# A change to a kernel

A Trainium2 kernel in raw Bass. Each change is traced through the code before it is run; then its result is given, and at the end why.

## The inputs

From the reference program:

~~~python
kernel_name = 'mk_dlrm_tower_d1_rec_r8_01dc1e'
~~~

The reference program's inputs, by name, type and shape:

~~~text
dense_ctx: float32 [1024, 16]
ids: int32 [1024, 32]
tbl_0: float32 [125000, 16]
tbl_1: float32 [1250, 16]
tbl_2: float32 [1000, 16]
tbl_3: float32 [125000, 16]
tbl_4: float32 [125000, 16]
tbl_5: float32 [1250, 16]
tbl_6: float32 [12500, 16]
tbl_7: float32 [1250, 16]
tbl_8: float32 [1000, 16]
tbl_9: float32 [1000, 16]
tbl_10: float32 [1250, 16]
tbl_11: float32 [125000, 16]
tbl_12: float32 [1250, 16]
tbl_13: float32 [12500, 16]
tbl_14: float32 [1250, 16]
tbl_15: float32 [1250, 16]
tbl_16: float32 [1000, 16]
tbl_17: float32 [1000, 16]
tbl_18: float32 [12500, 16]
tbl_19: float32 [125000, 16]
tbl_20: float32 [125000, 16]
tbl_21: float32 [1250, 16]
tbl_22: float32 [125000, 16]
tbl_23: float32 [125000, 16]
tbl_24: float32 [12500, 16]
tbl_25: float32 [125000, 16]
tbl_26: float32 [125000, 16]
tbl_27: float32 [125000, 16]
tbl_28: float32 [12500, 16]
tbl_29: float32 [125000, 16]
tbl_30: float32 [12500, 16]
tbl_31: float32 [1000, 16]
W_top1: float32 [272, 512]
b_top1: float32 [512]
W_top2: float32 [512, 256]
b_top2: float32 [256]
W_top3: float32 [256, 1]
L0_rec_W0: float32 [128, 1024]
L0_rec_b0: float32 [128]
L0_rec_W1: float32 [128, 2048]
L0_rec_b1: float32 [128]
L0_rec_W2: float32 [128, 2048]
L0_rec_b2: float32 [128]
~~~

## The kernel

This version passes the check below. Lines that stand in the diff are not repeated here, as marked.

~~~python
from contextlib import ExitStack
import concourse.bass as bass
from concourse import mybir
ALU = mybir.AluOpType
ACT = mybir.ActivationFunctionType
F32 = mybir.dt.float32
F32R = mybir.dt.float32r
I32 = mybir.dt.int32
U32 = mybir.dt.uint32
P = 128
FIELDS = 32
EMBED = 16
HALF = 64
QUAD = 4
COLS = QUAD * P
TILES_PER_BLOCK = EMBED // QUAD
ITEM = 2
GROUP = 4
CHUNKS = FIELDS * HALF // P
GROUPS = CHUNKS // GROUP
ITEMS = CHUNKS // ITEM
XROWS = FIELDS + FIELDS // 2
DENSE = 16
TOP1, TOP2 = 512, 256
def number(t):
    return TILES_PER_BLOCK * t[0] + t[1]
def after(t, n):
# ... lines 28 to 74 stand in the diff
    BLOCKS = batch // P
# ... lines 76 to 82 stand in the diff
        def ps(name, shape):
# ... lines 84 to 97 stand in the diff
        bias1 = sb("bias1", [P, 1])
        bias_sum = sb("bias_sum", [P, 2])
        neg_bias = sb("neg_bias", [P, 2])
        bias_all = sb("bias_all", [P, 2])
        bt1 = sb("bt1", [P, TOP1 // P])
        bt2 = sb("bt2", [P, TOP2 // P])
# ... lines 104 to 126 stand in the diff
        h0 = [ps(f"h0_{p}", [P, COLS]) for p in range(2)]
        h1 = ps("h1", [P, COLS])
        xT = ps("xT", [P, COLS])
        prep = [bank[:, :].rearrange("p (a b) -> p a b", b=P) for bank in y2]
        s_ids = sem("s_ids")
        s_w0 = sem("s_w0")
        s_w1 = sem("s_w1")
        s_w2 = sem("s_w2")
# ... lines 135 to 164 stand in the diff
        s_sum1 = sem("s_sum1")
        s_sum2 = sem("s_sum2")
        s_fold = sem("s_fold")
        s_z = sem("s_z")
        s_top = sem("s_top")
        s_relu = sem("s_relu")
        s_row = sem("s_row")
        s_out = sem("s_out")
        flat = lambda ap: ap.rearrange("p a b -> p (a b)")
        w1_raw = flat(spread[0][:, 0:4, :])
        w2_raw = flat(spread[0][:, 4:8, :])
# ... lines 176 to 186 stand in the diff
            sp.dma_start(ids_sb[:, :, :], ids.rearrange("(n p) f -> p n f", p=P)).then_inc(s_ids, 16)
            sp.dma_start(w0_raw, w0[:, :]).then_inc(s_w0, 16)
# ... lines 189 to 207 stand in the diff
                                         [[COLS, FIELDS], [GROUP * COLS, GROUP], [1, COLS]])
                                 ).then_inc(s_shifted, 16)
                sp.dma_start(shifted_tail[:, :], x[FIELDS // 2:XROWS, :]).then_inc(s_shifted, 16)
# ... lines 211 to 236 stand in the diff
                             y_rows[n][0:1, :]).then_inc(s_out, 16)
            sp.wait_ge(s_out, 32)
        @block.gpsimd
        def _(pool):
            pool.memset(ident[:, :], 0.0).then_inc(s_ones, 1)
            pool.wait_ge(s_ones, 1)
            pool.affine_select(out=ident[:, :], in_=ident[:, :], compare_op=ALU.not_equal, fill=1.0,
                               base=0, pattern=[[-1, P]], channel_multiplier=1).then_inc(s_ident, 1)
            pool.wait_ge(s_ids, 16)
            def next_ids(b):
# ... lines 247 to 279 stand in the diff
            with pool.Fori(0, BLOCKS - 2) as i:
                for k in range(START, START + TILES_PER_BLOCK):
                    slot((i, k))
            for k in range(START, 2 * TILES_PER_BLOCK + 1):
                slot((BLOCKS - 2, k))
        @block.tensor
        def _(pe):
            def turn(n, chunks, rows, source):
                if n >= 2:
                    pe.wait_ge(s_stored, n - 1)
                for c in range(chunks):
                    last = pe.transpose(prep[n % 2][0:rows, c, :], source(c), ident[:, :])
                last.then_inc(s_turned, 1)
            pe.wait_ge(s_ident, 1)
            pe.wait_ge(s_sym, 6)
            turn(0, GROUP, P, lambda c: w0_dist[:, P * c:P * (c + 1)])
            turn(1, 1, FIELDS, lambda c: w0_dist[:, P * GROUP:P * GROUP + FIELDS])
            pe.wait_ge(s_w1, 32)
            for g in range(GROUPS):
                turn(2 + g, GROUP, P, lambda c: w1_raw[:, P * (GROUP * g + c):P * (GROUP * g + c + 1)])
# ... lines 300 to 368 stand in the diff
                for k in range(START, START + TILES_PER_BLOCK):
                    slot((i, k))
# ... lines 371 to 378 stand in the diff
                for m in range(TOP1 // P):
                    if step >= len(banks):
                        pe.wait_ge(s_relu, step - len(banks) + 1)
                    bank = banks[step % len(banks)]
                    cols = slice(P * m, P * (m + 1))
                    pe.matmul(bank[:, :], wt1[:, 0, cols], z_kept[:, rows], start=True, stop=False)
                    pe.matmul(bank[:, :], wt1[:, 1, cols], z_last[:, rows], start=False, stop=False)
                    pe.matmul(bank[:, :], wt1_dense[:, cols], denseT[:, rows],
                              start=False, stop=True).then_inc(s_top, 1)
                    step += 1
            for n in range(2):
                pe.wait_ge(s_relu, TOP1 // P * (n + 1))
                for m in range(TOP2 // P):
                    pe.wait_ge(s_relu, step - len(banks) + 1)
                    bank = banks[step % len(banks)]
                    for c in range(TOP1 // P):
                        last = pe.matmul(bank[:, :], wt2[:, c, P * m:P * (m + 1)],
                                         hidden1[:, TOP1 // P * n + c, :], start=(c == 0), stop=(c == TOP1 // P - 1))
                    last.then_inc(s_top, 1)
                    step += 1
            for n in range(2):
                pe.wait_ge(s_relu, 2 * TOP1 // P + TOP2 // P * (n + 1))
                for c in range(TOP2 // P):
                    last = pe.matmul(y2[n][0:1, :], wt3[:, c:c + 1],
                                     hidden2[:, TOP2 // P * n + c, :], start=(c == 0), stop=(c == TOP2 // P - 1))
                last.then_inc(s_top, 1)
        @block.scalar
        def _(act):
            act.wait_ge(s_biases, 5 * 16)
# ... lines 408 to 416 stand in the diff
                act.copy(xrows[:, :], xT[0:XROWS, :]).then_inc(s_xrows, 1)
            def go_on(h, y, half, bias, s_h):
                lanes = slice(half * HALF, half * HALF + HALF)
                for to in (slice(0, HALF), slice(HALF, P)):
# ... lines 421 to 450 stand in the diff
                for k in range(START, START + TILES_PER_BLOCK):
                    slot((i, k))
# ... lines 453 to 459 stand in the diff
                    act.wait_ge(s_top, step + 1)
                    act.activation(hidden1[:, TOP1 // P * n + m, :], banks[step % len(banks)][:, :], ACT.Relu,
                                   bias=bt1[:, m:m + 1]).then_inc(s_relu, 1)
                    step += 1
            for n in range(2):
                for m in range(TOP2 // P):
                    act.wait_ge(s_top, step + 1)
                    act.activation(hidden2[:, TOP2 // P * n + m, :], banks[step % len(banks)][:, :], ACT.Relu,
                                   bias=bt2[:, m:m + 1]).then_inc(s_relu, 1)
                    step += 1
            for n in range(2):
                act.wait_ge(s_top, step + 1)
                act.copy(y_rows[n][0:1, :],
                         y2[n][0:1, :]).then_inc(s_row, 1)
                step += 1
        @block.vector
        def _(dve):
            wide = w0_wide.rearrange("p (f g) -> p f g", g=2 * FIELDS)
            raw = w0_raw.rearrange("p (f g) -> p f g", g=FIELDS)
            dve.wait_ge(s_w0, 16)
            for n in range(2):
                dve.tensor_tensor(wide[:, :, FIELDS * n:FIELDS * (n + 1)], raw, raw.rearrange("p f g -> p g f"),
                                  ALU.add).then_inc(s_sym, 1)
            dve.wait_ge(s_sym, 2)
            def diagonal(ap, width, start, count):
                return bass.AP(ap.tensor, ap.offset + start, [list(ap.ap[0]), [width + 1, count]])
            H = FIELDS // 2
            dve.tensor_copy(w0_dist[:, FIELDS:FIELDS * H].rearrange("p (d f) -> p d f", f=FIELDS),
                            bass.AP(w0_wide.tensor, w0_wide.offset + 1,
                                    [list(w0_wide.ap[0]), [1, H - 1], [2 * FIELDS + 1, FIELDS]])).then_inc(s_sym, 1)
            dve.tensor_copy(w0_dist[:, 0:FIELDS], diagonal(w0_raw, FIELDS, 0, FIELDS)).then_inc(s_sym, 1)
            dve.tensor_copy(w0_dist[:, FIELDS * H:FIELDS * H + H],
# ... lines 492 to 515 stand in the diff
            dve.tensor_scalar(neg_bias[:, :], bias_all[:, :], -1.0, None, ALU.mult).then_inc(s_neg, 1)
            dve.tensor_scalar(bias_sum[:, :], bias_all[:, :], float(EMBED), None, ALU.mult).then_inc(s_neg, 1)
            dve.wait_ge(s_neg, 2)
            dve.wait_ge(s_stored, PREP_GROUPS)
# ... lines 520 to 529 stand in the diff
                    return
                x = shifted if layer == 0 else spread[t[1] % 2]
                b = (xT, h0[t[1] % 2], h1)[layer]
                if layer == 1:
                    if n == 0:
                        dve.wait_ge(s_h0, number(t) + 1)
                    if n % (GROUP // ITEM) == 0:
# ... lines 537 to 553 stand in the diff
                                      ALU.max).then_inc(s_sum, 1)
                else:
                    dve.wait_ge(s_sum, number(t))
# ... lines 557 to 596 stand in the diff
                for k in range(START, START + TILES_PER_BLOCK):
                    slot((i, k))
            for k in range(START, TILES_PER_BLOCK + 1):
                slot((BLOCKS - 1, k))
            sum2((BLOCKS - 1, TILES_PER_BLOCK - 1))
TABLES = FIELDS
def kernel(**inputs):
    import numpy as np
    import concourse.bacc as bacc
    from concourse.bass_utils import run_bass_kernel_spmd
    nc = bacc.Bacc("TRN2", target_bir_lowering=False, num_devices=1)
    arrays = {}
    def dram(name):
        a = np.ascontiguousarray(inputs[name])
        arrays["in_" + name] = a
        return nc.dram_tensor("in_" + name, a.shape, mybir.dt.from_np(a.dtype), kind="ExternalInput").ap()
    batch = inputs["ids"].shape[0]
    tiles = batch // P * TILES_PER_BLOCK
    tables = [dram(f"tbl_{f}") for f in range(TABLES)]
    xcols = nc.dram_tensor("xcols", (tiles, XROWS, COLS), F32, kind="Internal").ap()
    out = nc.dram_tensor("out", (batch, 1), F32, kind="ExternalOutput").ap()
    dlrm_tower(nc, dram("dense_ctx"), dram("ids"), tables, dram("W_top1"), dram("b_top1"),
               dram("W_top2"), dram("b_top2"), dram("W_top3"), dram("L0_rec_W0"), dram("L0_rec_b0"),
               dram("L0_rec_W1"), dram("L0_rec_b1"), dram("L0_rec_W2"), dram("L0_rec_b2"), xcols, out)
    result = run_bass_kernel_spmd(nc, [arrays], core_ids=[0])
    return result.results[0]["out"]
~~~

## The check

Each version is built for the chip and then run in the instruction-level simulator with its race detector on. The run must end, and the outputs must be finite and agree with the reference within bounds. A version can fail by a data race, a semaphore race, a deadlock, NaN or inf, wrong values, a read of memory that it has not written, or a refusal by the build. The simulator fills memory that was never written with NaN and refuses most reads of bytes that still belong to an earlier tile.

## Change 1, to the kernel above

~~~diff
--- before.py
+++ after.py
@@ -28,47 +28,45 @@
     return (t[0], t[1] + n)
 def uses_of_parity(t):
     return TILES_PER_BLOCK // 2 * t[0] + t[1] // 2 + 1
-FIRST1 = 2
-WHERE0 = 3
-SLOT = [(1, j) for j in range(FIRST1)]
-for _j in range(ITEMS):
-    SLOT.append((2, _j))
-    if FIRST1 + _j < ITEMS:
-        SLOT.append((1, FIRST1 + _j))
-    if _j == WHERE0:
-        SLOT += [(0, 0), (0, 1), (0, 2)]
+TAIL = (0, -1)
+SLOT = [(1, 0), (1, 1), (2, 0), (1, 2), (2, 1), (1, 3), TAIL, (0, 0), (2, 2), (1, 4), (0, 1),
+        (2, 3), (1, 5), (2, 4), (1, 6), (2, 5), (1, 7), (2, 6), (2, 7)]
 START = 2
-TAIL = (0, 2)
-WHOLE, SPLIT = 0, 1
-KIND = {0: WHOLE, 1: WHOLE, 2: SPLIT}
-RING = {WHOLE: 5, SPLIT: 4}
-RAW_RING = 2
+WHOLE, BY_POOL, BY_DVE = range(3)
+SPLIT = (BY_POOL, BY_DVE)
+RING = (4, 4, 2)
+RAW_RING = (None, 2, 1)
+LOOKUPS_AFTER = (0, 1, 2, 1, 1, 2, 1)
+def kind_of(item):
+    if item[0] == 1:
+        return WHOLE
+    return BY_DVE if item[0] == 0 or item == (2, 6) else BY_POOL
 def slot_items(n, tiles):
     tile = {0: n + 1, 1: n, 2: n - 1}
     return [x for x in SLOT if 0 <= tile[x[0]] < tiles]
-def kind_items(items, kind):
-    return [x for x in items if KIND[x[0]] == kind and x != TAIL]
+def of_kind(items, kind):
+    return [x for x in items if x != TAIL and kind_of(x) == kind]
 class Plan:
     def __init__(self, tiles):
         self.tiles = tiles
-        self.steady = [len(kind_items(SLOT, kind)) for kind in (WHOLE, SPLIT)]
-        for kind in (WHOLE, SPLIT):
-            assert TILES_PER_BLOCK * self.steady[kind] % RING[kind] == 0
+        self.steady = [len(of_kind(SLOT, kind)) for kind in (WHOLE, *SPLIT)]
+        assert all(TILES_PER_BLOCK * n % ring == 0 for n, ring in zip(self.steady, RING))
+        assert all(TILES_PER_BLOCK * self.steady[kind] % RAW_RING[kind] == 0 for kind in SPLIT)
     def items(self, s):
         return slot_items(number(s), self.tiles) if isinstance(s[0], int) else SLOT
     def before(self, kind, n):
-        return sum(len(kind_items(slot_items(m, self.tiles), kind)) for m in range(-1, n))
+        return sum(len(of_kind(slot_items(m, self.tiles), kind)) for m in range(-1, n))
     def entry(self, s, item):
-        kind = KIND[item[0]]
-        rank = kind_items(self.items(s), kind).index(item)
+        kind = kind_of(item)
+        rank = of_kind(self.items(s), kind).index(item)
         if isinstance(s[0], int):
             return self.before(kind, number(s)) + rank
         return TILES_PER_BLOCK * self.steady[kind] * s[0] + self.before(kind, s[1]) + rank
     def place(self, s, item, ring):
-        kind = KIND[item[0]]
+        kind = kind_of(item)
         if isinstance(s[0], int):
-            return self.entry(s, item) % ring
-        return (self.before(kind, s[1]) + kind_items(SLOT, kind).index(item)) % ring
+            return self.entry(s, item) % ring[kind]
+        return (self.before(kind, s[1]) + of_kind(SLOT, kind).index(item)) % ring[kind]
 def dlrm_tower(nc, dense_ctx, ids, tables, w_top1, b_top1, w_top2, b_top2, w_top3,
                w0, b0, w1, b1, w2, b2, xcols, out):
     batch = ids.shape[0]
@@ -76,7 +74,7 @@
     TILES = BLOCKS * TILES_PER_BLOCK
     assert len(tables) == FIELDS
     plan = Plan(TILES)
-    LAST1, LAST2 = (1, ITEMS - 1), (2, ITEMS - 1)
+    LAST0, LAST1, LAST2 = (0, GROUP // ITEM - 1), (1, ITEMS - 1), (2, ITEMS - 1)
     with ExitStack() as ctx:
         def sb(name, shape, dt=F32):
             return ctx.enter_context(nc.sbuf_tensor(name, shape, dt))
@@ -84,14 +82,12 @@
             return ctx.enter_context(nc.psum_tensor(name, shape, F32))
         def sem(name):
             return ctx.enter_context(nc.semaphore(name))
-        w0T = sb("w0T", [P, GROUP, P])
+        w0T_high = sb("w0T_high", [P, GROUP, P], F32R)
+        w0T_low = sb("w0T_low", [P, GROUP, P], F32R)
         w0T_tail = sb("w0T_tail", [FIELDS, P])
         w1T = sb("w1T", [P, CHUNKS, P])
         w2T_high = sb("w2T_high", [P, CHUNKS, P], F32R)
         w2T_low = sb("w2T_low", [P, CHUNKS, P], F32R)
-        wt1 = sb("wt1", [P, 2, TOP1])
-        wt1_dense = sb("wt1_dense", [DENSE, TOP1])
-        wt2 = sb("wt2", [P, TOP1 // P, TOP2])
         wt3 = sb("wt3", [P, TOP2 // P])
         ident = sb("ident", [P, P])
         bias0 = sb("bias0", [P, 1])
@@ -104,23 +100,24 @@
         ids_sb = sb("ids_sb", [P, BLOCKS, FIELDS], I32)
         ids_now = sb("ids_now", [P, FIELDS], I32)
         looked_up = sb("looked_up", [P, FIELDS, EMBED])
-        emb = sb("emb", [P, EMBED, GROUP, FIELDS])
+        emb = sb("emb", [P, FIELDS, EMBED])
+        four_times = sb("four_times", [P, QUAD, GROUP, FIELDS])
         xrows = sb("xrows", [XROWS, COLS])
         shifted = sb("shifted", [P, GROUP, COLS])
         shifted_tail = sb("shifted_tail", [FIELDS, COLS])
         spread = [sb(f"spread{p}", [P, CHUNKS, COLS]) for p in range(2)]
         prod = [sb(f"prod{r}", [P, ITEM, COLS]) for r in range(RING[WHOLE])]
         prod_tail = sb("prod_tail", [FIELDS, COLS])
-        unsplit = [sb(f"unsplit{r}", [P, ITEM, COLS]) for r in range(RAW_RING)]
-        high = [sb(f"high{r}", [P, ITEM, COLS], F32R) for r in range(RING[SPLIT])]
-        low = [sb(f"low{r}", [P, ITEM, COLS], F32R) for r in range(RING[SPLIT])]
+        unsplit = [None] + [[sb(f"unsplit{kind}{r}", [P, ITEM, COLS]) for r in range(RAW_RING[kind])]
+                            for kind in SPLIT]
+        high = [None] + [[sb(f"high{kind}{r}", [P, ITEM, COLS], F32R) for r in range(RING[kind])]
+                         for kind in SPLIT]
+        low = [None] + [[sb(f"low{kind}{r}", [P, ITEM, COLS], F32R) for r in range(RING[kind])]
+                        for kind in SPLIT]
         acc_kept = sb("acc_kept", [P, COLS])
         acc_last = sb("acc_last", [P, COLS])
-        fold_kept = sb("fold_kept", [P, COLS // 2])
-        fold_last = sb("fold_last", [P, COLS // 2])
         z_kept = sb("z_kept", [P, batch])
         z_last = sb("z_last", [P, batch])
-        denseT = sb("denseT", [DENSE, batch])
         y0 = ps("y0", [P, COLS])
         y1 = ps("y1", [P, COLS])
         y2 = [ps(f"y2_{p}", [P, COLS]) for p in range(2)]
@@ -135,30 +132,31 @@
         s_dense = sem("s_dense")
         s_biases = sem("s_biases")
         s_top_w = sem("s_top_w")
+        s_top_b = sem("s_top_b")
         s_ones = sem("s_ones")
         s_ident = sem("s_ident")
         s_neg = sem("s_neg")
         s_sym = sem("s_sym")
         s_turned = sem("s_turned")
         s_stored = sem("s_stored")
-        s_w2_high = sem("s_w2_high")
+        s_w_high = sem("s_w_high")
+        s_denseT = sem("s_denseT")
         s_now = sem("s_now")
         s_block = sem("s_block")
         s_looked = sem("s_looked")
         s_emb = sem("s_emb")
+        s_four = sem("s_four")
         s_xT = sem("s_xT")
         s_xrows = sem("s_xrows")
         s_xcols = sem("s_xcols")
         s_shifted = sem("s_shifted")
         s_spread = [[sem(f"s_spread{p}{g}") for g in range(GROUPS)] for p in range(2)]
-        s_whole = sem("s_whole")
-        s_whole_used = sem("s_whole_used")
+        s_made = [sem(f"s_made{kind}") for kind in (WHOLE, *SPLIT)]
+        s_high = [None] + [sem(f"s_high{kind}") for kind in SPLIT]
+        s_low = [None] + [sem(f"s_low{kind}") for kind in SPLIT]
+        s_used = [sem(f"s_used{kind}") for kind in (WHOLE, *SPLIT)]
         s_tail = sem("s_tail")
         s_tail_used = sem("s_tail_used")
-        s_raw = sem("s_raw")
-        s_high = sem("s_high")
-        s_low = sem("s_low")
-        s_split_used = sem("s_split_used")
         s_h0 = sem("s_h0")
         s_h1 = sem("s_h1")
         s_sum0 = sem("s_sum0")
@@ -176,11 +174,15 @@
         w0_raw = flat(spread[0][:, 8:10, :])
         w0_wide = flat(spread[0][:, 10:14, :])
         w0_dist = flat(spread[0][:, 14:16, :])
-        dense_raw = shifted[:, 0, 0:BLOCKS * DENSE]
-        hidden1 = spread[0]
+        hidden1 = spread[0][:, 0:8, :]
+        wt1 = spread[0][:, 8:10, :]
+        wt2 = flat(spread[0][:, 10:12, :]).rearrange("p (c n) -> p c n", n=TOP2)
+        wt1_dense = spread[0][0:DENSE, 12, :]
+        denseT = flat(spread[0][0:DENSE, 13:15, :])
+        dense_raw = spread[0][:, 15, 0:BLOCKS * DENSE]
         hidden2 = spread[1]
         y_rows = [acc_kept, acc_last]
-        PREP_GROUPS = 2 + 2 * GROUPS + 2
+        PREP_GROUPS = 2 + 2 * GROUPS
         block = ctx.enter_context(nc.Block())
         @block.sync
         def _(sp):
@@ -189,19 +191,22 @@
             sp.dma_start(w1_raw[0:HALF, :], w1[HALF:P, :]).then_inc(s_w1, 16)
             sp.dma_start(w1_raw[HALF:P, :], w1[0:HALF, :]).then_inc(s_w1, 16)
             sp.dma_start(w2_raw, w2[:, :]).then_inc(s_w2, 16)
-            sp.dma_start(dense_raw.rearrange("p (n c) -> p n c", c=DENSE),
-                         dense_ctx.rearrange("(n p) c -> p n c", p=P)).then_inc(s_dense, 16)
             for to, of in ((bias0[HALF:P, :], b0[HALF:P]), (bias1[0:HALF, :], b1[HALF:P]),
                            (bias_all[0:HALF, 0:1], b0[0:HALF]), (bias_all[HALF:P, 0:1], b1[0:HALF]),
                            (bias_all[:, 1:2], b2)):
                 sp.dma_start(to, of.rearrange("(p a) -> p a", a=1)).then_inc(s_biases, 16)
             def load_factors(t):
+                stored, shifted_read = 16 * (number(t) + 1), None
+                if not (isinstance(t[0], int) and number(t) == 0):
+                    shifted_read = plan.entry(after(t, -2), LAST0) + 1
+                if not isinstance(t[0], int):
+                    stored, shifted_read = sp.snap(stored), sp.snap(shifted_read)
                 sp.wait_ge(s_xrows, number(t) + 1)
                 sp.dma_start(xcols[number(t)], xrows[:, :]).then_inc(s_xcols, 16)
-                sp.wait_ge(s_xcols, 16 * (number(t) + 1))
+                sp.wait_ge(s_xcols, stored)
                 x = xcols[number(t)]
-                if not (isinstance(t[0], int) and number(t) == 0):
-                    sp.wait_ge(s_tail, number(t))
+                if shifted_read is not None:
+                    sp.wait_ge(s_made[kind_of(LAST0)], shifted_read)
                 for j in range(GROUP):
                     sp.dma_start(shifted[FIELDS * j:FIELDS * (j + 1), :, :],
                                  bass.AP(x.tensor, x.offset + j * COLS,
@@ -211,26 +216,30 @@
                 k = t[1]
                 for g in range(GROUPS):
                     if not (isinstance(t[0], int) and number(t) < 2):
-                        sp.wait_ge(s_raw, plan.entry(after(t, -1), (2, GROUP // ITEM * (g + 1) - 1)) + 1)
+                        item = (2, GROUP // ITEM * (g + 1) - 1)
+                        sp.wait_ge(s_made[kind_of(item)], plan.entry(after(t, -1), item) + 1)
                     for half in range(2):
                         sp.dma_start(spread[k % 2][HALF * half:HALF * (half + 1), GROUP * g:GROUP * (g + 1), :],
                                      bass.AP(x.tensor, x.offset + (2 * GROUP * g + half) * COLS,
                                              [[0, HALF], [2 * COLS, GROUP], [1, COLS]])
                                      ).then_inc(s_spread[k % 2][g], 16)
+            sp.dma_start(wt3[:, :], w_top3.rearrange("(c p) n -> p (c n)", p=P), allow_slow_non_contiguous=True).then_inc(s_top_b, 16)
+            sp.dma_start(bt1[:, :], b_top1.rearrange("(c p) -> p c", p=P), allow_slow_non_contiguous=True).then_inc(s_top_b, 16)
+            sp.dma_start(bt2[:, :], b_top2.rearrange("(c p) -> p c", p=P), allow_slow_non_contiguous=True).then_inc(s_top_b, 16)
             sp.wait_ge(s_stored, PREP_GROUPS)
             load_factors((0, 0))
             load_factors((0, 1))
-            sp.dma_start(wt1[:, :, :], w_top1[0:2 * P, :].rearrange("(c p) n -> p c n", p=P)).then_inc(s_top_w, 16)
-            sp.dma_start(wt1_dense[:, :], w_top1[2 * P:2 * P + DENSE, :]).then_inc(s_top_w, 16)
-            sp.dma_start(wt2[:, :, :], w_top2.rearrange("(c p) n -> p c n", p=P)).then_inc(s_top_w, 16)
-            sp.dma_start(wt3[:, :], w_top3.rearrange("(c p) n -> p (c n)", p=P), allow_slow_non_contiguous=True).then_inc(s_top_w, 16)
-            sp.dma_start(bt1[:, :], b_top1.rearrange("(c p) -> p c", p=P), allow_slow_non_contiguous=True).then_inc(s_top_w, 16)
-            sp.dma_start(bt2[:, :], b_top2.rearrange("(c p) -> p c", p=P), allow_slow_non_contiguous=True).then_inc(s_top_w, 16)
             load_factors((0, 2))
             with sp.Fori(0, BLOCKS - 1) as i:
                 for k in range(START, START + TILES_PER_BLOCK):
                     load_factors((i, k + 1))
             load_factors((BLOCKS - 1, START + 1))
+            sp.wait_ge(s_made[kind_of(LAST2)], plan.entry((BLOCKS - 1, TILES_PER_BLOCK - 1), LAST2) + 1)
+            sp.dma_start(dense_raw.rearrange("p (n c) -> p n c", c=DENSE),
+                         dense_ctx.rearrange("(n p) c -> p n c", p=P)).then_inc(s_dense, 16)
+            sp.dma_start(wt1, w_top1[0:2 * P, :].rearrange("(c p) n -> p c n", p=P)).then_inc(s_top_w, 16)
+            sp.dma_start(wt1_dense, w_top1[2 * P:2 * P + DENSE, :]).then_inc(s_top_w, 16)
+            sp.dma_start(wt2, w_top2.rearrange("(c p) n -> p c n", p=P)).then_inc(s_top_w, 16)
             for n in range(2):
                 sp.wait_ge(s_row, n + 1)
                 sp.dma_start(out.rearrange("b a -> a b")[:, TOP1 * n:TOP1 * (n + 1)],
@@ -247,33 +256,41 @@
                 pool.tensor_copy(ids_now[:, :], ids_sb[:, bass.ds(b, 1), :]).then_inc(s_now, 1)
                 pool.wait_ge(s_now, b + 1)
                 pool.sem_inc(s_block, 1)
+            def begin(b):
+                pool.wait_ge(s_looked, 16 * FIELDS * b)
+                pool.wait_ge(s_emb, b)
+                next_ids(b)
             def look_up(f):
                 pool.indirect_dma_start(
                     out=looked_up[:, f, :], out_offset=None, in_=tables[f][:, :],
                     in_offset=bass.IndirectOffsetOnAxis(ap=ids_now[:, f:f + 1].bitcast(U32), axis=0),
                 ).then_inc(s_looked, 16)
             def split_low(s, item):
-                e = plan.entry(s, item)
-                r = plan.place(s, item, RING[SPLIT])
-                pool.wait_ge(s_high, e + 1)
-                pool.tensor_tensor(low[r][:, :, :], unsplit[plan.place(s, item, RAW_RING)][:, :, :],
-                                   high[r][:, :, :].bitcast(F32), ALU.subtract).then_inc(s_low, 1)
+                e, kind = plan.entry(s, item), BY_POOL
+                pool.wait_ge(s_high[kind], e + 1)
+                r = plan.place(s, item, RING)
+                pool.tensor_tensor(low[kind][r][:, :, :], unsplit[kind][plan.place(s, item, RAW_RING)][:, :, :],
+                                   high[kind][r][:, :, :].bitcast(F32), ALU.subtract).then_inc(s_low[kind], 1)
             def slot(s):
-                items = plan.items(s)
-                quarter = (s[1] + 1) % TILES_PER_BLOCK
-                b = s[0] + (s[1] + 1) // TILES_PER_BLOCK + 1
-                look = not isinstance(b, int) or b < BLOCKS
-                if look and quarter == 0:
-                    pool.wait_ge(s_looked, 16 * FIELDS * b)
-                    pool.wait_ge(s_emb, b)
-                    next_ids(b)
-                for n in range(ITEMS):
-                    if (2, n) in items:
-                        split_low(s, (2, n))
-                    if look:
-                        look_up(FIELDS // TILES_PER_BLOCK * quarter + n)
+                quarter = (s[1] + 2) % TILES_PER_BLOCK
+                b = s[0] + (s[1] + 2) // TILES_PER_BLOCK + 1
+                left = list(range(FIELDS // TILES_PER_BLOCK)) if not isinstance(b, int) or b < BLOCKS else []
+                mine = of_kind(plan.items(s), BY_POOL)
+                for n, item in enumerate(mine):
+                    split_low(s, item)
+                    if n == 1 and left and quarter == 0:
+                        begin(b)
+                    if n >= 1:
+                        for _ in range(LOOKUPS_AFTER[n]):
+                            if left:
+                                look_up(FIELDS // TILES_PER_BLOCK * quarter + left.pop(0))
+                for f in left:
+                    look_up(FIELDS // TILES_PER_BLOCK * quarter + f)
             next_ids(0)
             for f in range(FIELDS):
+                look_up(f)
+            begin(1)
+            for f in range(FIELDS // TILES_PER_BLOCK):
                 look_up(f)
             for k in range(-1, START):
                 slot((0, k))
@@ -300,69 +317,79 @@
             pe.wait_ge(s_w2, 16)
             for g in range(GROUPS):
                 turn(2 + GROUPS + g, GROUP, P, lambda c: w2_raw[:, P * (GROUP * g + c):P * (GROUP * g + c + 1)])
-            pe.wait_ge(s_dense, 16)
-            for g in range(2):
-                turn(2 + 2 * GROUPS + g, GROUP, DENSE,
-                     lambda c: dense_raw[:, DENSE * (GROUP * g + c):DENSE * (GROUP * g + c + 1)])
             pe.wait_ge(s_stored, PREP_GROUPS)
             def turn_x(t):
-                q = t[1] % TILES_PER_BLOCK
-                if q == 0:
-                    pe.wait_ge(s_emb, t[0] + t[1] // TILES_PER_BLOCK + 1)
+                pe.wait_ge(s_four, number(t) + 1)
                 if not (isinstance(t[0], int) and number(t) == 0):
                     pe.wait_ge(s_xrows, number(t))
-                    pe.wait_ge(s_tail, number(t))
+                    pe.wait_ge(s_made[kind_of(LAST0)], plan.entry(after(t, -2), LAST0) + 1)
                 for e in range(QUAD):
                     last = pe.transpose(xT[:, P * e:P * (e + 1)],
-                                        emb[:, QUAD * q + e, :, :].rearrange("p a f -> p (a f)"), ident[:, :])
+                                        four_times[:, e, :, :].rearrange("p a f -> p (a f)"), ident[:, :])
                 last.then_inc(s_xT, 1)
+            def accumulator(s, layer):
+                return y2[(s[1] - 1) % 2] if layer == 2 else (y0, y1)[layer]
+            def begin_layer(s, layer):
+                if layer == 0:
+                    pe.wait_ge(s_h0, number(s) + 1)
+                    pe.wait_ge(s_sum0, number(s) + 1)
+                elif layer == 1:
+                    pe.wait_ge(s_h1, number(s))
+                    pe.wait_ge(s_sum1, number(s))
+                elif not isinstance(s[0], int) or number(s) >= 2:
+                    pe.wait_ge(s_sum2, number(s) - 2)
             def multiply(s, item):
                 layer, n = item
-                chunks = range(ITEM * n, ITEM * (n + 1))
+                y = accumulator(s, layer)
                 if item == TAIL:
+                    begin_layer(s, 0)
                     pe.wait_ge(s_tail, number(s) + 2)
-                    pe.matmul(y0[:, :], w0T_tail[:, :], prod_tail[:, :],
-                              start=False, stop=True).then_inc(s_tail_used, 1)
+                    pe.matmul(y[:, :], w0T_tail[:, :], prod_tail[:, :], start=True, stop=False).then_inc(s_tail_used, 1)
                     return
-                if n == 0:
-                    if layer == 0:
-                        pe.wait_ge(s_h0, number(s) + 1)
-                        pe.wait_ge(s_sum0, number(s) + 1)
-                    elif layer == 1:
-                        pe.wait_ge(s_h1, number(s))
-                        pe.wait_ge(s_sum1, number(s))
-                    else:
-                        if not isinstance(s[0], int) or number(s) >= 2:
-                            pe.wait_ge(s_sum2, number(s) - 2)
-                e = plan.entry(s, item)
-                if KIND[layer] == WHOLE:
-                    y, w = (y0, w0T) if layer == 0 else (y1, w1T)
-                    z = prod[plan.place(s, item, RING[WHOLE])]
-                    pe.wait_ge(s_whole, e + 1)
-                    for c in chunks:
-                        last = pe.matmul(y[:, :], w[:, c, :], z[:, c - chunks[0], :], start=(c == 0),
-                                         stop=(item == LAST1 and c == chunks[-1]))
-                    last.then_inc(s_whole_used, 1)
+                if n == 0 and layer > 0:
+                    begin_layer(s, layer)
+                e, kind = plan.entry(s, item), kind_of(item)
+                if kind == WHOLE:
+                    z = prod[plan.place(s, item, RING)]
+                    pe.wait_ge(s_made[kind], e + 1)
+                    for c in range(ITEM):
+                        last = pe.matmul(y[:, :], w1T[:, ITEM * n + c, :], z[:, c, :], start=(n == 0 and c == 0),
+                                         stop=(item == LAST1 and c == ITEM - 1))
+                    last.then_inc(s_used[kind], 1)
                 else:
-                    r = plan.place(s, item, RING[SPLIT])
-                    pe.wait_ge(s_high, e + 1)
-                    for c in chunks:
-                        for w in (w2T_high, w2T_low):
-                            pe.matmul(y2[(s[1] - 1) % 2][:, :], w[:, c, :], high[r][:, c - chunks[0], :],
-                                      start=(c == 0 and w is w2T_high), stop=False)
-                    pe.wait_ge(s_low, e + 1)
-                    for c in chunks:
-                        last = pe.matmul(y2[(s[1] - 1) % 2][:, :], w2T_high[:, c, :], low[r][:, c - chunks[0], :], start=False,
-                                         stop=(item == LAST2 and c == chunks[-1]))
-                    last.then_inc(s_split_used, 1)
+                    z = high[kind][plan.place(s, item, RING)]
+                    pe.wait_ge(s_high[kind], e + 1)
+                    for c in range(ITEM):
+                        for w in ((w0T_high, w0T_low) if layer == 0 else (w2T_high, w2T_low)):
+                            pe.matmul(y[:, :], w[:, ITEM * n + c, :], z[:, c, :],
+                                      start=(layer == 2 and n == 0 and c == 0 and w is w2T_high), stop=False)
+            def multiply_low(s, item):
+                layer, n = item
+                kind = kind_of(item)
+                z = low[kind][plan.place(s, item, RING)]
+                pe.wait_ge(s_low[kind], plan.entry(s, item) + 1)
+                for c in range(ITEM):
+                    last = pe.matmul(accumulator(s, layer)[:, :], (w0T_high if layer == 0 else w2T_high)[:, ITEM * n + c, :],
+                                     z[:, c, :], start=False, stop=(item in (LAST0, LAST2) and c == ITEM - 1))
+                last.then_inc(s_used[kind], 1)
             def slot(s):
                 items = plan.items(s)
-                if (0, 0) in items and (1, 0) not in items:
-                    turn_x(after(s, 1))
+                nxt = after(s, 2)
+                turn_after = (2, 4) if (2, 4) in items else items[-1]
+                waiting = None
                 for item in items:
                     multiply(s, item)
-                    if item == (1, 0) and (0, 0) in items:
-                        turn_x(after(s, 1))
+                    if waiting:
+                        multiply_low(s, waiting)
+                    waiting = item if item != TAIL and kind_of(item) != WHOLE else None
+                    if item == turn_after and (not isinstance(s[0], int) or number(nxt) < TILES):
+                        if waiting and item == items[-1]:
+                            multiply_low(s, waiting)
+                            waiting = None
+                        turn_x(nxt)
+                if waiting:
+                    multiply_low(s, waiting)
+            turn_x((0, 0))
             for k in range(-1, START):
                 slot((0, k))
             with pe.Fori(0, BLOCKS - 1) as i:
@@ -371,8 +398,16 @@
             for k in range(START, TILES_PER_BLOCK + 1):
                 slot((BLOCKS - 1, k))
             banks = [y0, y1, h0[0], h1, xT, h0[1]]
+            pe.wait_ge(s_dense, 16)
+            pe.wait_ge(s_h1, TILES)
+            for b in range(BLOCKS):
+                last = pe.transpose((y0, xT)[b // GROUP][0:DENSE, P * (b % GROUP):P * (b % GROUP + 1)],
+                                    dense_raw[:, DENSE * b:DENSE * (b + 1)], ident[:, :])
+            last.then_inc(s_denseT, 1)
+            pe.wait_ge(s_denseT, 2)
             pe.wait_ge(s_z, 2 * BLOCKS)
-            pe.wait_ge(s_top_w, 6 * 16)
+            pe.wait_ge(s_top_w, 3 * 16)
+            pe.wait_ge(s_top_b, 3 * 16)
             step = 0
             for n in range(2):
                 rows = slice(TOP1 * n, TOP1 * (n + 1))
@@ -408,9 +443,14 @@
             def take_rows(t):
                 b = t[0] + t[1] // TILES_PER_BLOCK
                 act.wait_ge(s_looked, 16 * FIELDS * (b + 1))
+                act.copy(emb[:, :, :], looked_up[:, :, :]).then_inc(s_emb, 1)
+            def repeat_fields(t):
+                q = t[1] % TILES_PER_BLOCK
+                act.wait_ge(s_emb, t[0] + t[1] // TILES_PER_BLOCK + 1)
                 act.wait_ge(s_xT, number(t))
-                act.copy(emb[:, :, :, :], looked_up.rearrange("p f e -> p e f").unsqueeze(2).to_broadcast(
-                    [P, EMBED, GROUP, FIELDS])).then_inc(s_emb, 1)
+                act.copy(four_times[:, :, :, :],
+                         emb[:, :, QUAD * q:QUAD * (q + 1)].rearrange("p f e -> p e f").unsqueeze(2).to_broadcast(
+                             [P, QUAD, GROUP, FIELDS])).then_inc(s_four, 1)
             def take_x(t):
                 act.wait_ge(s_xT, number(t) + 1)
                 act.wait_ge(s_xcols, 16 * number(t))
@@ -421,30 +461,41 @@
                     last = act.activation(h[to, :], y[lanes, :], ACT.Relu, bias=bias[lanes, :])
                 last.then_inc(s_h, 1)
             def split_high(s, item):
-                e = plan.entry(s, item)
-                act.wait_ge(s_raw, e + 1)
-                if not isinstance(e, int) or e >= RING[SPLIT]:
-                    act.wait_ge(s_split_used, e - RING[SPLIT] + 1)
-                act.copy(high[plan.place(s, item, RING[SPLIT])][:, :, :],
-                         unsplit[plan.place(s, item, RAW_RING)][:, :, :]).then_inc(s_high, 1)
+                e, kind = plan.entry(s, item), kind_of(item)
+                act.wait_ge(s_made[kind], e + 1)
+                if not isinstance(e, int) or e >= RING[kind]:
+                    act.wait_ge(s_used[kind], e - RING[kind] + 1)
+                act.copy(high[kind][plan.place(s, item, RING)][:, :, :],
+                         unsplit[kind][plan.place(s, item, RAW_RING)][:, :, :]).then_inc(s_high[kind], 1)
             def slot(s):
                 items = plan.items(s)
-                nxt = after(s, 1)
-                if (0, 0) in items:
+                nxt = after(s, 2)
+                more = not isinstance(s[0], int) or number(nxt) < TILES
+                ready_after = (2, 0) if (2, 0) in items else None
+                if more and not ready_after:
                     if nxt[1] % TILES_PER_BLOCK == 0:
                         take_rows(nxt)
+                    repeat_fields(nxt)
+                for item in items:
+                    if item != TAIL and kind_of(item) != WHOLE:
+                        split_high(s, item)
+                    if more and item == ready_after:
+                        if nxt[1] % TILES_PER_BLOCK == 0:
+                            take_rows(nxt)
+                        repeat_fields(nxt)
+                if LAST0 in items:
+                    act.wait_ge(s_used[kind_of(LAST0)], plan.entry(s, LAST0) + 1)
+                    go_on(h0[(s[1] + 1) % 2], y0, 1, bias0, s_h0)
+                if more:
                     take_x(nxt)
-                for item in items:
-                    if KIND[item[0]] == SPLIT:
-                        split_high(s, item)
-                if (0, 0) in items:
-                    act.wait_ge(s_tail_used, number(nxt) + 1)
-                    go_on(h0[nxt[1] % 2], y0, 1, bias0, s_h0)
-                if (1, 0) in items:
-                    act.wait_ge(s_whole_used, plan.entry(s, LAST1) + 1)
-                    if (2, 0) in items:
-                        act.wait_ge(s_raw, plan.entry(s, LAST2) + 1)
+                if LAST1 in items:
+                    act.wait_ge(s_used[WHOLE], plan.entry(s, LAST1) + 1)
+                    if LAST2 in items:
+                        act.wait_ge(s_made[kind_of(LAST2)], plan.entry(s, LAST2) + 1)
                     go_on(h1, y1, 0, bias1, s_h1)
+            take_rows((0, 0))
+            repeat_fields((0, 0))
+            take_x((0, 0))
             for k in range(-1, START):
                 slot((0, k))
             with act.Fori(0, BLOCKS - 1) as i:
@@ -453,7 +504,10 @@
             for k in range(START, TILES_PER_BLOCK + 1):
                 slot((BLOCKS - 1, k))
             banks = [y0, y1, h0[0], h1, xT, h0[1]]
-            act.wait_ge(s_top_w, 6 * 16)
+            act.wait_ge(s_top_b, 3 * 16)
+            act.wait_ge(s_denseT, 1)
+            act.copy(denseT[:, 0:TOP1], y0[0:DENSE, :])
+            act.copy(denseT[:, TOP1:2 * TOP1], xT[0:DENSE, :]).then_inc(s_denseT, 1)
             step = 0
             for n in range(2):
                 for m in range(TOP1 // P):
@@ -492,24 +546,18 @@
                             diagonal(w0_raw, FIELDS, H, H)).then_inc(s_sym, 1)
             dve.tensor_copy(w0_dist[:, FIELDS * H + H:FIELDS * (H + 1)],
                             diagonal(w0_raw, FIELDS, H * FIELDS, H)).then_inc(s_sym, 1)
-            homes = [w0T[:, :, :], w0T_tail[:, :]]
+            homes = [w0T_high[:, :, :], w0T_tail[:, :]]
             homes += [w1T[:, GROUP * g:GROUP * (g + 1), :] for g in range(GROUPS)]
             homes += [w2T_high[:, GROUP * g:GROUP * (g + 1), :] for g in range(GROUPS)]
-            homes += [denseT[:, TOP1 * g:TOP1 * (g + 1)] for g in range(2)]
+            lows = {0: w0T_low[:, :, :]}
+            lows.update({2 + GROUPS + g: w2T_low[:, GROUP * g:GROUP * (g + 1), :] for g in range(GROUPS)})
             for n, home in enumerate(homes):
                 dve.wait_ge(s_turned, n + 1)
-                if n == 1:
-                    source = prep[1][0:FIELDS, 0, :]
-                elif n >= 2 + 2 * GROUPS:
-                    source = prep[n % 2][0:DENSE, :, :].rearrange("p a b -> p (a b)")
-                else:
-                    source = prep[n % 2][:, :, :]
-                if n in range(2 + GROUPS, 2 + 2 * GROUPS):
-                    g = n - 2 - GROUPS
-                    dve.tensor_copy(home, source).then_inc(s_w2_high, 1)
-                    dve.wait_ge(s_w2_high, g + 1)
-                    dve.tensor_tensor(w2T_low[:, GROUP * g:GROUP * (g + 1), :], source, home.bitcast(F32),
-                                      ALU.subtract).then_inc(s_stored, 1)
+                source = prep[1][0:FIELDS, 0, :] if n == 1 else prep[n % 2]
+                if n in lows:
+                    dve.tensor_copy(home, source).then_inc(s_w_high, 1)
+                    dve.wait_ge(s_w_high, sorted(lows).index(n) + 1)
+                    dve.tensor_tensor(lows[n], source, home.bitcast(F32), ALU.subtract).then_inc(s_stored, 1)
                 else:
                     dve.tensor_copy(home, source).then_inc(s_stored, 1)
             dve.wait_ge(s_biases, 5 * 16)
@@ -520,10 +568,9 @@
             def multiply(s, item):
                 layer, n = item
                 t = after(s, {0: 1, 1: 0, 2: -1}[layer])
-                if item == (0, 0):
+                if item == TAIL:
                     dve.wait_ge(s_shifted, 16 * (GROUP + 1) * (number(t) + 1))
                     dve.wait_ge(s_xT, number(t) + 1)
-                if item == TAIL:
                     dve.wait_ge(s_tail_used, number(t))
                     dve.tensor_tensor(prod_tail[:, :], shifted_tail[:, :], xT[0:FIELDS, :],
                                       ALU.mult).then_inc(s_tail, 1)
@@ -537,17 +584,23 @@
                         dve.wait_ge(s_spread[t[1] % 2][n // (GROUP // ITEM)], 32 * uses_of_parity(t))
                 if item == (2, 0):
                     dve.wait_ge(s_h1, number(t) + 1)
-                e = plan.entry(s, item)
-                if KIND[layer] == WHOLE:
-                    if not isinstance(e, int) or e >= RING[WHOLE]:
-                        dve.wait_ge(s_whole_used, e - RING[WHOLE] + 1)
-                    z, made = prod[plan.place(s, item, RING[WHOLE])], s_whole
+                e, kind = plan.entry(s, item), kind_of(item)
+                if kind == WHOLE:
+                    if not isinstance(e, int) or e >= RING[kind]:
+                        dve.wait_ge(s_used[kind], e - RING[kind] + 1)
+                    z = prod[plan.place(s, item, RING)]
                 else:
-                    if not isinstance(e, int) or e >= RAW_RING:
-                        dve.wait_ge(s_low, e - RAW_RING + 1)
-                    z, made = unsplit[plan.place(s, item, RAW_RING)], s_raw
+                    if not isinstance(e, int) or e >= RAW_RING[kind]:
+                        dve.wait_ge(s_low[kind], e - RAW_RING[kind] + 1)
+                    z = unsplit[kind][plan.place(s, item, RAW_RING)]
                 dve.tensor_tensor(z[:, :, :], x[:, ITEM * n:ITEM * (n + 1), :],
-                                  b[:, :].unsqueeze(1).to_broadcast([P, ITEM, COLS]), ALU.mult).then_inc(made, 1)
+                                  b[:, :].unsqueeze(1).to_broadcast([P, ITEM, COLS]), ALU.mult).then_inc(s_made[kind], 1)
+            def split_low(s, item):
+                e, kind = plan.entry(s, item), BY_DVE
+                dve.wait_ge(s_high[kind], e + 1)
+                r = plan.place(s, item, RING)
+                dve.tensor_tensor(low[kind][r][:, :, :], unsplit[kind][plan.place(s, item, RAW_RING)][:, :, :],
+                                  high[kind][r][:, :, :].bitcast(F32), ALU.subtract).then_inc(s_low[kind], 1)
             def add_up(acc, y, lanes, col, t, s_sum):
                 if t[1] % TILES_PER_BLOCK == 0:
                     dve.tensor_scalar(acc[lanes, :], y[lanes, :], neg_bias[lanes, col:col + 1], None,
@@ -557,40 +610,45 @@
                     dve.scalar_tensor_tensor(out=acc[lanes, :], in0=y[lanes, :],
                                              scalar=neg_bias[lanes, col:col + 1], in1=acc[lanes, :],
                                              op0=ALU.max, op1=ALU.add).then_inc(s_sum, 1)
-            def fold(acc, half, z, col, t, s_sum):
+            def fold(acc, z, col, t, s_sum):
                 b = t[0] + t[1] // TILES_PER_BLOCK
                 dve.wait_ge(s_sum, number(t) + 1)
-                dve.tensor_tensor(half[:, :], acc[:, 0:COLS // 2], acc[:, COLS // 2:COLS],
+                dve.tensor_tensor(acc[:, 0:COLS // 2], acc[:, 0:COLS // 2], acc[:, COLS // 2:COLS],
                                   ALU.add).then_inc(s_fold, 1)
                 dve.wait_ge(s_fold, 2 * b + col + 1)
-                dve.scalar_tensor_tensor(out=z[:, bass.ds(P * b, P)], in0=half[:, 0:P],
-                                         scalar=bias_sum[:, col:col + 1], in1=half[:, P:2 * P],
+                dve.scalar_tensor_tensor(out=z[:, bass.ds(P * b, P)], in0=acc[:, 0:P],
+                                         scalar=bias_sum[:, col:col + 1], in1=acc[:, P:2 * P],
                                          op0=ALU.add, op1=ALU.add).then_inc(s_z, 1)
             KEPT0, KEPT1, ALL = slice(0, HALF), slice(HALF, P), slice(0, P)
             def sum0(t):
-                dve.wait_ge(s_tail_used, number(t) + 1)
+                dve.wait_ge(s_used[kind_of(LAST0)], plan.entry(after(t, -1), LAST0) + 1)
                 add_up(acc_kept, y0, KEPT0, 0, t, s_sum0)
             def sum1(t):
-                dve.wait_ge(s_whole_used, plan.entry(t, LAST1) + 1)
+                dve.wait_ge(s_used[WHOLE], plan.entry(t, LAST1) + 1)
                 add_up(acc_kept, y1, KEPT1, 0, t, s_sum1)
                 if t[1] % TILES_PER_BLOCK == TILES_PER_BLOCK - 1:
                     dve.wait_ge(s_sum0, number(t) + 1)
-                    fold(acc_kept, fold_kept, z_kept, 0, t, s_sum1)
+                    fold(acc_kept, z_kept, 0, t, s_sum1)
             def sum2(t):
-                dve.wait_ge(s_split_used, plan.entry(after(t, 1), LAST2) + 1)
+                dve.wait_ge(s_used[kind_of(LAST2)], plan.entry(after(t, 1), LAST2) + 1)
                 add_up(acc_last, y2[t[1] % 2], ALL, 1, t, s_sum2)
                 if t[1] % TILES_PER_BLOCK == TILES_PER_BLOCK - 1:
-                    fold(acc_last, fold_last, z_last, 1, t, s_sum2)
+                    fold(acc_last, z_last, 1, t, s_sum2)
             def slot(s):
-                items = plan.items(s)
-                for item in items:
+                waiting = None
+                for item in plan.items(s):
                     multiply(s, item)
+                    if waiting:
+                        split_low(s, waiting)
+                    waiting = item if item != TAIL and kind_of(item) == BY_DVE else None
                     if item == (2, 0):
                         sum1(after(s, -1))
-                    if item == (1, 3):
+                    if item == (1, 2):
                         sum0(s)
                     if item == (2, 3) and s[1] >= START:
                         sum2(after(s, -2))
+                if waiting:
+                    split_low(s, waiting)
             for k in range(-1, START):
                 slot((0, k))
             with dve.Fori(0, BLOCKS - 1) as i:
~~~

### Trace

1. Hunks in order.
   - Schedule: `SLOT` is rewritten with `TAIL = (0, -1)` ahead of (0,0). There are three kinds, `RING = (4, 4, 2)` and `RAW_RING = (None, 2, 1)`, with `kind_of` and `of_kind`.
   - SBUF: `w0T` becomes high/low, `four_times` is added, `emb` is smaller, and `unsplit`, `high` and `low` are per kind. The fold buffers, `wt1`, `wt2` and `denseT` are removed, the last three becoming views of `spread[0]`.
   - Semaphores: lists `s_made`, `s_high`, `s_low`, `s_used`, plus `s_four`, `s_denseT`, `s_top_b`.
   - SP: `load_factors` waits on `s_made`; the dense input, `wt1`, `wt1_dense` and `wt2` load at the end.
   - Pool: `begin`, lookups one tile earlier, `split_low` for BY_POOL only.
   - PE: `turn_x` two tiles ahead, `multiply_low` delayed by one item, dense transposes at the end.
   - ACT: `repeat_fields`, `split_high` per kind, `denseT` copies.
   - DVE: `w0T_low` preparation, its own delayed `split_low`, in-place `fold`.

2. Does SBUF still fit? Bytes per partition: w0T high and low 4096, tail 512, w1T 8192, w2T pair 16384, ident, wt3 and biases about 580, ids 1152, looked_up, emb and four_times 6144, xrows 2048, shifted 8192, shifted_tail 2048, spread 65536, prod 16384, prod_tail 2048, unsplit 3 x 4096 = 12288, high 24576, low 24576, acc 4096, z 8192. The sum is about 207,050. The Trainium skill's SBUF page gives about 208 KiB usable, 212,992 bytes. It fits.

3. Do the asserts in `Plan` hold? `TILES_PER_BLOCK` is 4. Steady counts are WHOLE 8, BY_POOL 7 ((2,0) to (2,5) and (2,7)), BY_DVE 3 ((0,0), (0,1), (2,6)). 32 % 4, 28 % 4 and 12 % 2 are 0; for the raw rings 28 % 2 and 12 % 1 are 0. All pass.

4. The first slot, s = (0,-1). `slot_items(-1, tiles)` gives layer 0 tile 0, layer 1 tile -1, layer 2 tile -2. Only layer 0 survives: `[TAIL, (0,0), (0,1)]`. `before(BY_DVE, -1)` sums over `range(-1, -1)`, so it is 0. Entries are therefore (0,0) -> 0 and (0,1) -> 1. Both sit in `unsplit[2][0]`, since the raw ring is 1.

5. Inputs of that slot. SP runs `load_factors((0, 0))` after `s_xrows >= 1`. PE runs `turn_x((0, 0))` before its slots, with `s_four >= 1` met by ACT's `repeat_fields((0, 0))`. That waits for `s_emb >= 1`, met by `take_rows((0, 0))`, and for `s_xT >= 0`. ACT's `take_x((0, 0))` then raises `s_xrows` to 1. `s_shifted` reaches 80. DVE TAIL waits for `s_tail_used >= 0`, which holds. The start-up chain has no cycle up to here.

6. DVE in that slot, instruction by instruction. The body is
   `multiply(s, item)`, then `if waiting: split_low(s, waiting)`, then the update of `waiting`.
   - TAIL: product into `prod_tail`, `s_tail` = 1, `waiting = None`.
   - (0,0): e = 0, `e >= RAW_RING[kind]` is 0 >= 1, false, so no wait. Product into `unsplit[2][0]`, `s_made[2]` = 1. `waiting = (0,0)`.
   - (0,1): `multiply` comes first. e = 1, 1 >= 1 is true, so DVE executes `dve.wait_ge(s_low[kind], e - RAW_RING[kind] + 1)`, that is `s_low[2] >= 1`.

7. Who can raise `s_low[2]` to 1? Pool's `split_low` is fixed to `kind = BY_POOL` and increments `s_low[1]`. The only increment of `s_low[2]` is in DVE's own `split_low`, and the call for (0,0) is issued after `multiply(s, (0,1))` returns. It sits behind the wait on the same instruction stream. ACT's `split_high` of (0,0) does run and raises `s_high[2]` to 1, but that does not touch `s_low[2]`. The DVE stream stops for ever.

8. Could a later slot's shape show that this reading is wrong? In slot 0 the items are (1,0), (1,1), (1,2), (1,3), TAIL, (0,0), (1,4), (0,1), and so on: (1,4) separates the two, so `split_low((0,0))` is issued before (0,1). In a steady slot (2,2) and (1,4) stand between them, and (2,7) follows (2,6), after which `split_low((2,6))` closes the slot. The end-of-slot `if waiting` also frees the last item. Only slot -1, where filtering removes every separator, makes the two BY_DVE items adjacent. Both `for k in range(-1, START): slot((0, k))` on DVE and the item list confirm that it is run.

9. How do the other engines stand then? PE in slot -1 needs `s_sum0 >= 0` and `s_h0 >= 0`, does the TAIL, multiplies high (0,0), then waits in `multiply` for `s_high[2] >= 2` on (0,1). ACT waits for `s_made[2] >= 2`. Both depend on DVE. SP in `load_factors((0, 1))` needs `s_xrows >= 2`, which needs `turn_x((0,1))`, behind PE's stall. Every path ends at DVE.

10. Could anything fail earlier, during preparation? For n = 0, `w0T_high` is copied, then `s_w_high >= 1`, then `w0T_low` is subtracted: one PSUM input and one SBUF input, legal for VectorE. For w2, `sorted(lows)` is [0, 6, 7, 8, 9], so its values run 2 to 5 in order. `PREP_GROUPS` is 10 and there are 10 homes. Each bank's next turn waits for `s_stored`. No fault there.

11. Remaining places. `turn_x` for tile s+2 waits for `plan.entry(s, LAST0) + 1`, covering DVE's last read of `xT` for tile s+1. `load_factors` uses the same entry for `shifted`. `four_times` is rewritten only after `s_xT >= number(t)`, so PE has finished reading it. The dense transposes wait for `s_h1 >= TILES`, and the new weights wait for the last layer-2 product before overwriting `spread[0]`. The in-place `fold` reads and writes the same aligned range. None of these is met before slot -1.

12. Weighing: the self-wait of steps 6 and 7 depends on no timing, since the value 1 must come from an instruction behind the wait in the same stream. It is met at the first layer-0 products, before any output. The forecast is a deadlock on the vector engine in slot -1, with all other engines queued behind it.

Verdict before the run: it deadlocks (chance of passing: 3 in 100).

### Result

The version deadlocked.

~~~text
DeadlockException: Deadlock detected!
simulate(): machine quiescent with 29 timeline(s) still parked — deadlock:
  core 0 I-1087: parked on SemWait { wait: SyncWait { sync_type: semaphore, id: 137, ant_name: Some("s_high2"), wait_mode: sem_ge_imm, wait_value: Some(2), wait_reg: None }, receive_overhead_ns: 29 }
  core 0 I-2273: parked on SemWait { wait: SyncWait { sync_type: semaphore, id: 135, ant_name: Some("s_made2"), wait_mode: sem_ge_imm, wait_value: Some(2), wait_reg: None }, receive_overhead_ns: 8 }
[cut]
~~~

## Trying a fix

Steps 6 and 7 found it. The printed waits, `s_high2` at 2 and `s_made2` at 2, await the (0,1) product blocked behind `s_low[2] >= 1`; the rest is cut. DVE must issue the pending `split_low` before a second BY_DVE product, keeping the delay elsewhere.

~~~diff
--- before.py
+++ after.py
@@ -638,4 +638,7 @@
                 waiting = None
                 for item in plan.items(s):
+                    if waiting and kind_of(item) == BY_DVE:
+                        split_low(s, waiting)
+                        waiting = None
                     multiply(s, item)
                     if waiting:
~~~

In slot -1 the low part of (0,0) now waits only for `s_high[2] >= 1`, which ACT supplies from the first product, so `s_low[2]` reaches 1 before (0,1) asks for it. Steady slots keep their order, since no two BY_DVE items are adjacent, and entries and buffers are unchanged. PE's delayed low product fits the ring of 2. The remaining risk lies in later code never reached before: loop registers, the dense tail and the shared space in `spread[0]`. Chance of passing: 79 in 100.

The patched version failed with a data race.

~~~text
RaceCondition: Single-core race (core 0)
WRITE(acc_kept) without proper synchronization with prior op READ(acc_kept) which is DVE instruction #122, but this WRITE is only synchronized with DVE instructions through #121.
Prior Instruction I-3177 : DVE TensorScalarPtr out=[dt.float32@z_kept_set:R[DVE_tmp_3175][[1024, 128], [1, 128]]] in=[dt.float32@acc_kept_set:[[512, 128], [1, 128]], dt.float32@bias_sum_set:[[2, 128], [1, 1]], dt.float32@acc_kept_set+128:[[512, 128], [1, 128]]] op0=AluOpType.add reverse0=False op1=AluOpType.add reverse1=False apply_transpose=False is_tensor_scalar_addr=False is_scalar_tensor_tensor=True is_tensor_tensor_scan=False negate_second_output=False  update:S[s_z]++1
[cut]
~~~

### A second try, on top of the first

The deadlock is gone; the message shows a race that it had hidden. Prior instruction #122 is the second instruction of `fold`: it reads `acc_kept` and `acc_kept+128`, writes `z_kept` and increments `s_z`. Later `sum0` opens the next block, and the `tensor_scalar` of `add_up` overwrites `acc_kept`. That first-tile branch has no wait, so it is ordered only through #121, the in-place sum guarded by `s_fold`. Change 1 removed `fold_kept`: there the last read of the accumulator was the instruction that `s_fold` covered. DVE must therefore wait for `s_z` before the accumulator is reused. The folds alternate, kept then last, so after block b and column col the count is 2b + col + 1. Placing the wait at the end of `fold` covers `acc_last` too and needs no case for the first block. The message is cut after the prior instruction.

~~~diff
--- before.py
+++ after.py
@@ -620,4 +620,5 @@
                                          scalar=bias_sum[:, col:col + 1], in1=acc[:, P:2 * P],
                                          op0=ALU.add, op1=ALU.add).then_inc(s_z, 1)
+                dve.wait_ge(s_z, 2 * b + col + 1)
             KEPT0, KEPT1, ALL = slice(0, HALF), slice(HALF, P), slice(0, P)
             def sum0(t):
~~~

The wait puts the read of `acc_kept` or `acc_last` before every later overwrite by DVE. Its value is raised by the instruction directly before it, and it has the form of the existing `s_fold` wait, so it brings no deadlock: kept reaches 2b + 1, last 2b + 2. Buffers and arithmetic stay unchanged. The remaining risk is code not yet reached, chiefly the closing slots, the `denseT` copies and the weights placed in `spread[0]`. Chance of passing: 85 in 100.

The patched version passed the check.

The run confirms both patches together (the patched version was not run on a chip); neither hunk was proven alone in a passing run. Both faults are cured, but the `s_z` wait stands earlier than needed: DVE items between the fold and the next overwrite could precede it, and after the last block's folds DVE does not overwrite the accumulators again. The first branch of `add_up` is the later place for it.

## Why change 1 failed

A stream cannot pass a wait whose only increment it issues later; this follows from the code. The Trainium skill's PSUM page calls VectorE's queue strict FIFO. Before the change DVE's wait on `s_low` was served by Pool's stream. A chip would hang too (not run).

The second fault has another rule, shown by the check: issue order on DVE does not stand in for a wait between one instruction's read and a later instruction's overwrite of the same bytes. `fold_kept` and `fold_last` kept the second fold instruction off the accumulator, so the `s_fold` wait covered its last read. What a chip does at this race was not run.

The trace in hindsight. The forecast was right, by the true cause. Steps 6 and 7 decided it, and step 8 correctly isolated slot -1.

Step 11 has two false phrases, neither touching the verdict. "the new weights wait for the last layer-2 product": the wait names slot `(BLOCKS - 1, TILES_PER_BLOCK - 1)`, number 31, whose layer 2 tile is 30, the last user of `spread[0]`; tile 31 multiplies later, from `spread[1]`. "The in-place `fold` reads and writes the same aligned range": `out` and `in0` are columns 0 to 255, but `in1` is 256 to 511.

That step also left unchecked the next block's rewrite of the accumulator after the second fold instruction reads it. The second run showed this to be a real race, hidden by the deadlock. The pass of the patched version settles the preparation, the start-up, the closing slots and the `spread[0]` views as far as the check goes.

To carry over. When an engine's delayed half-step frees a buffer that the same engine refills, list the items of every slot shape, the filtered first and last ones included, and check that the freeing step is issued before the refill's wait for it. When a scratch buffer is removed, find the new last read of the tensor that replaces it and check that a wait covers it before the next overwrite.
